# A change to a kernel

A Trainium2 kernel in raw Bass. Each change is traced through the code before it is run; then its result is given, and at the end why.

## The inputs

From the reference program:

~~~python
kernel_name = 'mk_metaformer_d1_conv_nchw512_r4_29a44b'
_drawn_inputs = setup_inputs
def setup_inputs(seed: int=0):
    np.random.seed(seed)
    _w = jnp.asarray
    def _rec_inputs():
        import jax
        import jax.numpy as jnp
        _gk = jax.random.key(seed)
        x = -0.0003482 + 1 * jax.random.normal(jax.random.fold_in(_gk, 1), (4, 128, 24, 24), jnp.float32)
        return x
    x = _rec_inputs()
    def _L0_conv_setup():
        import jax, jax.numpy as jnp
        import numpy as np
        HEADS = 8
        DIM = 128
        SCALE = (DIM // HEADS) ** (-0.5)
        key = jax.random.key(seed)
        k1, k2, k3, k4 = jax.random.split(key, 4)
        B, C, H, W = (4, DIM, 24, 24)
        x = jax.random.normal(k1, (B, C, H, W), dtype=jnp.float32)
        w_qkv = jax.random.normal(k2, (3 * DIM, DIM), dtype=jnp.float32) * DIM ** (-0.5)
        w_out = jax.random.normal(k3, (DIM, DIM), dtype=jnp.float32) * DIM ** (-0.5)
        b_out = jax.random.normal(k4, (DIM,), dtype=jnp.float32) * 0.01
        return {'x': x, 'w_qkv': w_qkv, 'w_out': w_out, 'b_out': b_out}
    _L0_conv_all = _L0_conv_setup()
    _L0_conv_in = {k: v for k, v in _L0_conv_all.items() if k in ('w_qkv', 'w_out', 'b_out')}
    del _L0_conv_all
    def _L0_ffn_setup():
        import jax, jax.numpy as jnp
        import numpy as np
        K = 2
        key = jax.random.key(seed)
        k1, k2, k3, k4 = jax.random.split(key, 4)
        B, L, D, H, E = (8, 256, 128, 256, 16)
        x = jax.random.normal(k1, (B, L, D), dtype=jnp.float32)
        W_gate = jax.random.normal(k2, (D, E), dtype=jnp.float32) * 0.02
        W1 = jax.random.normal(k3, (E, D, H), dtype=jnp.float32) * 0.02
        W2 = jax.random.normal(k4, (E, H, D), dtype=jnp.float32) * 0.02
        return {'x': x, 'W_gate': W_gate, 'W1': W1, 'W2': W2}
    _L0_ffn_all = _L0_ffn_setup()
    _L0_ffn_in = {k: v for k, v in _L0_ffn_all.items() if k in ('W_gate', 'W1', 'W2')}
    del _L0_ffn_all
    return {'x': x, 'L0_conv_w_qkv': _L0_conv_in['w_qkv'], 'L0_conv_w_out': _L0_conv_in['w_out'], 'L0_conv_b_out': _L0_conv_in['b_out'], 'L0_ffn_W_gate': _L0_ffn_in['W_gate'], 'L0_ffn_W1': _L0_ffn_in['W1'], 'L0_ffn_W2': _L0_ffn_in['W2']}
def setup_inputs(seed=0):
    import zlib
    import numpy as np
    out = dict(_drawn_inputs(seed))
    spreads = {}
    factors = {'L0_conv_b_out': 5.786, 'L0_ffn_W_gate': 8.0, 'L0_ffn_W1': 8.0, 'L0_ffn_W2': 8.0}
    for name, (base, spread) in spreads.items():
        noise = np.random.default_rng([zlib.crc32(name.encode()), seed]).standard_normal(out[name].shape)
        drawn = base * np.exp(spread * noise) if base else spread * noise
        out[name] = jnp.asarray(drawn.astype(out[name].dtype))
    for name, factor in factors.items():
        out[name] = (out[name] * factor).astype(out[name].dtype)
    return out
~~~

## The kernel

This version passes the check below.

~~~python
from contextlib import ExitStack
import numpy as np
import concourse.bass as bass
from concourse import mybir
F32 = mybir.dt.float32
BF16 = mybir.dt.bfloat16
I32 = mybir.dt.int32
U32 = mybir.dt.uint32
ALU = mybir.AluOpType
ACT = mybir.ActivationFunctionType
AX = mybir.AxisListType
P = 128
B, C, H, W = 4, 128, 24, 24
HEADS = 8
HD = C // HEADS
SCALE = HD ** -0.5
E = 16
HID = 256
NHALF = HID // P
EPS_C = 1e-6
EPS_T = 1e-5
TOK = B * H * W
TOPK = 2
RG = 4
WP = 32
GT = RG * W
HF = 2
HQ = HEADS // HF
NP = HEADS // 2
GROUPS = [4, 4, 4, 4, 4, 4]
NCH = len(GROUPS)
FIRST = [sum(GROUPS[:k]) for k in range(NCH)]
NGX = max(GROUPS)
CTX = NGX * GT
NBLK = TOK // P
DONE = [0] + [(FIRST[k] + GROUPS[k]) * GT // P for k in range(NCH)]
NBX = max(DONE[k + 1] - DONE[k] for k in range(NCH))
TS = 128
CAP = 2560
IDC, E0C, G0C, DGC, NMC, RSC = (C + i for i in range(6))
RW = C + 6
RA = E + RW
NT = (TOPK * TOK + E * (TS - 1)) // TS
XB = 16
WB = 4
NB = 4
E2 = 2 * E
YROWS = TOPK * TOK
WARM = 6
IN_RANGE = "clamped where the tile table is worked out"
SKIP = 8192
WCOLS = HID + NHALF * C
TLC = E + C
def build(nc, x, w_qkvT, w_out, w_outT, b_out, w_gate, w12, out):
    x_v = x.rearrange("b c h w -> c b (h w)")
    out_v = out.rearrange("b c h w -> c b (h w)")
    slots = nc.dram_tensor("slots", (E * CAP, RW), F32, kind="Internal").ap()
    y_rows = nc.dram_tensor("y_rows", (YROWS, C), F32, kind="Internal").ap()
    ctx = ExitStack()
    with ctx:
        def sb(name, shape, dt=F32):
            return ctx.enter_context(nc.sbuf_tensor(name, shape, dt))
        def sem(name):
            return ctx.enter_context(nc.semaphore(name))
        x_sb = sb("x_sb", [P, TOK])
        xb_sb = sb("xb_sb", [P, TOK])
        o_all = sb("o_all", [P, TOK])
        wT = sb("wT", [P, 3, C])
        wout_sb = sb("wout_sb", [P, C])
        bo = sb("bo", [P, 1])
        wg = sb("wg", [P, E])
        w_sb = sb("w_sb", [P, E, WCOLS])
        id_rows = sb("id_rows", [P, TLC])
        wgc, ident = id_rows[:, 0:E], id_rows[:, E:]
        pj_rows = sb("pj_rows", [P, TLC])
        cmat = sb("cmat", [P, P])
        avg = sb("avg", [P, P])
        tri = sb("tri", [P, P], BF16)
        ones = sb("ones", [P, P], BF16)
        hmask = sb("hmask", [P, HEADS])
        kmask = sb("kmask", [P, HQ])
        hscale = sb("hscale", [P, HF, HQ])
        pmask = sb("pmask", [P, 2])
        iota_e = sb("iota_e", [P, E], U32)
        ebase = sb("ebase", [1, E])
        ebase_b = sb("ebase_b", [1, E], BF16)
        zero_c = sb("zero_c", [P, 1])
        eps_c = sb("eps_c", [P, 1])
        eps_t = sb("eps_t", [P, 1])
        lnv = sb("lnv", [P, CTX])
        lnv2 = sb("lnv2", [P, NBX])
        zeros = sb("zeros", [P, 512], BF16)
        pad_rows = sb("pad_rows", [P, RW])
        sq = [sb(f"sq{i}", [P, CTX]) for i in range(2)]
        rstd = sb("rstd", [P, CTX])
        xn = [sb(f"xn{i}", [P, NGX * RG * WP]) for i in range(2)]
        qs = [sb(f"qs{i}", [P, NGX * RG * WP]) for i in range(2)]
        km = [sb(f"km{i}", [P, HQ, CTX]) for i in range(2)]
        vs = [sb(f"vs{i}", [P, NGX * C]) for i in range(2)]
        NSX = HF * NGX * HQ
        mx = sb("mx", [P, NSX])
        den = sb("den", [P, NSX])
        rden = sb("rden", [P, NSX])
        es = [sb(f"es{i}", [P, NSX * W]) for i in range(2)]
        ex = [sb(f"ex{i}", [P, NSX, WP]) for i in range(2)]
        exT = [sb(f"exT{i}", [P, NSX, WP]) for i in range(2)]
        av0 = sb("av0", [P, CTX])
        trow = sb("trow", [P, NBLK, RA])
        bst = sb("bst", [P, NBX, 6])
        bmv = sb("bmv", [P, NBX, 2])
        m8 = sb("m8", [P, NBX, 8])
        i8 = sb("i8", [P, NBX, 8], U32)
        nb0 = sb("nb0", [P, NBX])
        dm = sb("dm", [P, NBX])
        dmr = sb("dmr", [P, NBX])
        junk = sb("junk", [P, NBX, E])
        esum = sb("esum", [P, NBX])
        e2 = sb("e2", [P, NBX])
        rg = sb("rg", [P, NBX])
        oh = sb("oh", [P, NBLK, TOPK, E], BF16)
        mt = sb("mt", [P, NBX, E], BF16)
        macc = sb("macc", [P, NBX, E], BF16)
        prod = sb("prod", [P, NBX, TOPK, E])
        destf = sb("destf", [P, NBX, TOPK])
        dest = sb("dest", [P, NBLK, TOPK], U32)
        iota_p = sb("iota_p", [P, 1])
        iota_s = sb("iota_s", [P, 1])
        cnt = sb("cnt", [P, 2, E])
        nt_i = sb("nt_i", [P, 2, E], I32)
        nt_f = sb("nt_f", [P, 2, E])
        case_nt = sb("case_nt", [P, 2, E])
        case_row = sb("case_row", [P, 2, E])
        case_cnt = sb("case_cnt", [P, 2, E])
        case_e = sb("case_e", [P, 2, E])
        ct_f = sb("ct_f", [P, E2])
        one_e = sb("one_e", [P, E2])
        facts = sb("facts", [P, 5, E2 + 1])
        mine = sb("mine", [P, E2])
        sums5 = sb("sums5", [P, 5])
        list_row = sb("list_row", [P, 1])
        start = sb("start", [P, 1])
        none = sb("none", [P, 1])
        vals = sb("vals", [P, 3])
        offs_i = sb("offs_i", [P, 2, NT], I32)
        rowoff, woff = offs_i[:, 0, :], offs_i[:, 1, :]
        skip = sb("skip", [P, NT])
        ecol = sb("ecol", [P, NT])
        we = [sb(f"we{i}", [P, WCOLS]) for i in range(WB)]
        xs_all = sb("xs_all", [P, XB, RW])
        xs = [xs_all[:, i, :] for i in range(XB)]
        xq = [sb(f"xq{i}", [P, TS]) for i in range(2)]
        xT = [sb(f"xT{i}", [P, TS]) for i in range(2)]
        hT = [sb(f"hT{i}", [P, NHALF, TS]) for i in range(2)]
        y_sb = [sb(f"y_sb{i}", [P, C]) for i in range(XB)]
        is1 = sb("is1", [P, NB])
        more = sb("more", [P, NB])
        off1 = sb("off1", [P, NB])
        ret = sb("ret", [P, XB], U32)
        gate = sb("gate", [P, XB])
        FB = 4
        YB = [(m, min(m + FB, NBLK)) for m in range(0, NBLK, FB)]
        yk = sb("yk", [P, NBLK, TOPK * C])
        ysum = sb("ysum", [P, NBLK, C])
        tT = o_all
        fin = x_sb
        ps = ctx.enter_context(nc.psum_tensor("ps", [P, 8 * 512], F32))
        def bank(i, n=512, p=P):
            return ps[0:p, i * 512:i * 512 + n]
        XC_Q, VAR_K, S0, POS_B, AV0, V_B, TR_B = 0, 1, 2, 3, 4, 4, 6
        CNT = ps[0:P, 5 * 512:5 * 512 + E2]
        TAB = ps[0:P, 5 * 512 + 128:5 * 512 + 128 + 3 * NT]
        def ct(k):
            return GROUPS[k] * GT
        def cols(k):
            return slice(FIRST[k] * GT, (FIRST[k] + GROUPS[k]) * GT)
        def blocks(k):
            return range(DONE[k], DONE[k + 1])
        def nblk(k):
            return DONE[k + 1] - DONE[k]
        def s_view(k):
            return ps[:, S0 * 512:(S0 + 2) * 512].rearrange("p (f n) -> p f n", f=HF)[:, :, 0:GROUPS[k] * HQ * W] \
                .rearrange("p f (a j) -> p f a j", j=W)
        def pos_view(k):
            return bank(POS_B, nblk(k) * E)
        def av_view(k):
            return ps[:, AV0 * 512:(AV0 + 4) * 512].rearrange("p (r n) -> p r n", r=RG)[:, :, 0:2 * GROUPS[k] * W] \
                .rearrange("p r (a n) -> p r a n", a=2)
        s_cst = sem("s_cst")
        s_cstv = sem("s_cstv")
        s_carrier = sem("s_carrier")
        s_masks = sem("s_masks")
        s_xin = [sem(f"s_xin{i}") for i in range(3)]
        s_wqkv = sem("s_wqkv")
        s_wout = sem("s_wout")
        s_wg = sem("s_wg")
        s_bo = sem("s_bo")
        s_wl = sem("s_wl")
        s_pre = sem("s_pre")
        s_wgc = sem("s_wgc")
        s_wtp = sem("s_wtp")
        s_wt = sem("s_wt")
        s_v = sem("s_v")
        s_xc = sem("s_xc")
        s_sq = sem("s_sq")
        s_var = sem("s_var")
        s_xn = sem("s_xn")
        s_qp = sem("s_qp")
        s_kp = sem("s_kp")
        s_q = sem("s_q")
        s_km = sem("s_km")
        s_vp = sem("s_vp")
        s_vs = sem("s_vs")
        s_s = sem("s_s")
        s_sub = sem("s_sub")
        s_e = sem("s_e")
        s_et = sem("s_et")
        s_av = sem("s_av")
        s_av0 = sem("s_av0")
        s_o = sem("s_o")
        s_xb = sem("s_xb")
        s_lg = sem("s_lg")
        s_tl = sem("s_tl")
        s_m0 = sem("s_m0")
        s_oh = sem("s_oh")
        s_gx = sem("s_gx")
        s_pos = sem("s_pos")
        s_pr = sem("s_pr")
        s_macc = sem("s_macc")
        s_meta = sem("s_meta")
        s_scat = [sem(f"s_scat{i}") for i in range(2)]
        s_cnt = sem("s_cnt")
        s_facts = sem("s_facts")
        s_tabp = sem("s_tabp")
        s_tab = sem("s_tab")
        s_ld = [sem(f"s_ld{i}") for i in range(XB)]
        s_xq = sem("s_xq")
        s_trx = sem("s_trx")
        s_xT = sem("s_xT")
        s_h = sem("s_h")
        s_g = sem("s_g")
        s_is1 = sem("s_is1")
        s_off1 = sem("s_off1")
        s_ret = sem("s_ret")
        s_we = sem("s_we")
        s_yp = sem("s_yp")
        s_y = sem("s_y")
        s_ysc = [sem(f"s_ysc{i}") for i in range(XB)]
        s_yk = [sem(f"s_yk{i}") for i in range(len(YB))]
        s_ys0 = sem("s_ys0")
        s_ys = sem("s_ys")
        s_yt = sem("s_yt")
        s_fin = sem("s_fin")
        s_out = sem("s_out")
        s_rs, s_mx, s_den, s_rden, s_nrm, s_bst, s_bmv, s_rs2, s_m8, s_i8, s_dm, s_rg, s_lnv, s_lnv2, s_mt, s_df = [
            sem(f"s_{k}") for k in (
                "rs", "mx", "den", "rden", "nrm", "bst", "bmv", "rs2", "m8", "i8", "dm", "rg", "lnv", "lnv2", "mt", "df")]
        NCST = 13
        def has(k):
            return 0 <= k < NCH
        XCUT = [0, 576, 1152, TOK]
        def xpiece(k):
            return next(i for i in range(3) if cols(k).stop <= XCUT[i + 1])
        def at(t):
            return t % XB
        def used(t):
            return 16 * (t // XB + 1)
        block = ctx.enter_context(nc.Block())
        @block.sync
        def _(sp):
            sp.dma_start(x_sb[:, 0:576], x_v[:, 0, :]).then_inc(s_xin[0], 16)
            sp.dma_start(wT[:, :, :], w_qkvT.rearrange("c (a o) -> c a o", a=3)).then_inc(s_wqkv, 16)
            sp.dma_start(x_sb[:, 576:1152], x_v[:, 1, :]).then_inc(s_xin[1], 16)
            sp.dma_start(x_sb[:, 1152:].rearrange("c (b n) -> c b n", b=2), x_v[:, 2:, :]).then_inc(s_xin[2], 16)
            sp.wait_ge(s_cstv, 2)
            sp.wait_ge(s_xin[2], 16)
            sp.dma_start(slots.rearrange("(e p) w -> p e w", e=E)[0:TS, :, :],
                         pad_rows[:, :].unsqueeze(1).broadcast_to([P, E, RW])).then_inc(s_pre, 16)
            sp.dma_start(w_sb[:, :, :], w12.rearrange("e d n -> d e n")).then_inc(s_wl, 16)
            early = -(-(TOPK * DONE[NCH - 1] * P - E * (TS - 1)) // TS)
            sp.wait_ge(s_tab, 1)
            sp.wait_ge(s_scat[0], 16 * TOPK * DONE[NCH - 1])
            def load(off, t):
                sp.dma_start(xs[at(t)], slots[bass.DynSlice(off, TS), :]).then_inc(s_ld[at(t)], 16)
            def offsets(t, n):
                return nc.values_load_multi_w_load_instructions(
                    rowoff[0:1, t:t + n], engines=(sp.engine,), min_val=0, max_val=E * CAP - TS,
                    skip_runtime_bounds_check_because=IN_RANGE)[1]
            assert early < XB
            for t0 in range(0, NT, NB):
                n = min(NB, NT - t0)
                for t, off in zip(range(t0, t0 + n), offsets(t0, n)):
                    if t == early:
                        sp.wait_ge(s_scat[1], 16 * TOPK * (NBLK - DONE[NCH - 1]))
                    if t >= XB:
                        sp.wait_ge(s_xq, t - XB + 1)
                        sp.wait_ge(s_ret, t - XB + 1)
                    load(off, t)
            for t in range(NT - XB, NT):
                sp.wait_ge(s_ysc[at(t)], used(t))
            y_v = y_rows.rearrange("(n p k) d -> p n (k d)", k=TOPK, p=P)
            for b, (n0, n1) in enumerate(YB):
                sp.dma_start(yk[:, n0:n1, :], y_v[:, n0:n1, :]).then_inc(s_yk[b], 16)
            for b in range(B):
                sp.wait_ge(s_fin, -(-(b + 1) * (TOK // B) // (FB * P)))
                sp.dma_start(out_v[:, b, :], fin[:, b * (TOK // B):(b + 1) * (TOK // B)]).then_inc(s_out, 16)
            sp.wait_ge(s_out, 16 * B)
        @block.gpsimd
        def _(pool):
            g = nc.gpsimd
            g.memset(ident, 0.0).then_inc(s_cst, 1)
            g.memset(tri[:, :], 0.0).then_inc(s_cst, 1)
            g.memset(hmask[:, :], 1.0).then_inc(s_cst, 1)
            pool.wait_ge(s_cst, 3)
            g.affine_select(out=ident, in_=ident, compare_op=ALU.not_equal, fill=1.0,
                            base=0, pattern=[[-1, P]], channel_multiplier=1).then_inc(s_cst, 1)
            g.affine_select(out=tri[:, :], in_=tri[:, :], compare_op=ALU.is_ge, fill=1.0,
                            base=0, pattern=[[-1, P]], channel_multiplier=1).then_inc(s_cst, 1)
            g.affine_select(out=hmask[:, :], in_=hmask[:, :], compare_op=ALU.is_ge, fill=0.0,
                            base=0, pattern=[[-HD, HEADS]], channel_multiplier=1).then_inc(s_cst, 1)
            pool.wait_ge(s_cst, 6)
            g.affine_select(out=hmask[:, :], in_=hmask[:, :], compare_op=ALU.is_ge, fill=0.0,
                            base=HD - 1, pattern=[[HD, HEADS]], channel_multiplier=-1).then_inc(s_cst, 1)
            exact = dict(allow_small_or_imprecise_dtypes=True)
            g.iota(iota_e[:, :], pattern=[[1, E]], base=0, channel_multiplier=0).then_inc(s_cst, 1)
            g.iota(ebase[:, :], pattern=[[CAP, E]], base=0, channel_multiplier=0, **exact).then_inc(s_cst, 1)
            g.iota(iota_s[:, :], pattern=[[0, 1]], base=0, channel_multiplier=TS, **exact).then_inc(s_cst, 1)
            g.iota(iota_p[:, :], pattern=[[0, 1]], base=0, channel_multiplier=1, **exact).then_inc(s_cst, 1)
            g.iota(trow[:, :, E + IDC], pattern=[[TOPK * P, NBLK]], base=0, channel_multiplier=TOPK, **exact)
            g.iota(case_e[:, :, :], pattern=[[0, 2], [1, E]], base=0, channel_multiplier=0, **exact).then_inc(s_cst, 1)
            g.memset(case_row[:, :, :], 0.0).then_inc(s_cst, 1)
            g.memset(macc[:, :, :], 0.0)
            def with_bias(k):
                pool.wait_ge(s_xin[xpiece(k)], 16)
                g.tensor_scalar(xb_sb[:, cols(k)], x_sb[:, cols(k)], bo[:, 0:1], None, ALU.add).then_inc(s_xb, 1)
            def add_counts(k):
                pool.wait_ge(s_oh, k + 1)
                n = nblk(k)
                if k > 0:
                    pool.wait_ge(s_macc, k)
                g.tensor_tensor(mt[:, 0:n, :], oh[:, DONE[k]:DONE[k + 1], 0, :], oh[:, DONE[k]:DONE[k + 1], 1, :],
                                ALU.add).then_inc(s_mt, 1)
                pool.wait_ge(s_mt, k + 1)
                pool.wait_ge(s_pos, k + 1)
                g.tensor_tensor(macc[:, 0:n, :], macc[:, 0:n, :], mt[:, 0:n, :], ALU.add).then_inc(s_macc, 1)
            def scatter_rows(k):
                pool.wait_ge(s_meta, k + 1)
                pool.sem_inc(s_carrier, 1)
                for b in blocks(k):
                    if b == DONE[k] + 1 and k + 2 < NCH:
                        pool.wait_ge(s_av, k + 3)
                    for j in range(TOPK):
                        g.indirect_dma_start(
                            out=slots[:, :], out_offset=bass.IndirectOffsetOnAxis(ap=dest[:, b, j:j + 1], axis=0),
                            in_=trow[:, b, E:RA], in_offset=None).then_inc(s_scat[k // (NCH - 1)], 16)
            pool.wait_ge(s_bo, 16)
            for k in range(NCH):
                with_bias(k)
            pool.wait_ge(s_pre, 16)
            for k in range(NCH):
                if k + 1 < NCH:
                    add_counts(k)
                scatter_rows(k)
            def scatter_outputs(t):
                b = at(t)
                pool.wait_ge(s_y, t + 1)
                pool.sem_inc(s_carrier, 1)
                g.indirect_dma_start(
                    out=y_rows[:, :], out_offset=bass.IndirectOffsetOnAxis(ap=ret[:, b:b + 1], axis=0),
                    in_=y_sb[b][:, :], in_offset=None,
                    bounds_check=YROWS - 1, oob_is_err=False).then_inc(s_ysc[b], 16)
            for t in range(NT):
                scatter_outputs(t)
        @block.scalar
        def _(act):
            a = nc.scalar
            act.dma_start(wg[:, :], w_gate).then_inc(s_wg, 16)
            act.dma_start(wout_sb[:, :], w_out).then_inc(s_wout, 16)
            act.dma_start(pj_rows[:, E:], w_outT).then_inc(s_wout, 16)
            act.dma_start(bo[:, :], b_out.rearrange("(c a) -> c a", a=1)).then_inc(s_bo, 16)
            act.preload_act_table_set("natural_log_exp_and_others")
            def gate_weights():
                act.wait_ge(s_wtp, 1)
                a.activation(wgc, bank(S0, E), ACT.Copy).then_inc(s_wgc, 1)
                act.wait_ge(s_wtp, 2)
                a.activation(pj_rows[:, 0:E], bank(S0 + 1, E), ACT.Copy).then_inc(s_wt, 1)
            def squares(k, c):
                act.wait_ge(s_xc, k + 1)
                a.activation(sq[c][:, 0:ct(k)], bank(XC_Q, ct(k)), ACT.Square).then_inc(s_sq, 1)
            def channel_rstd(k):
                act.wait_ge(s_var, k + 1)
                if k > 0:
                    act.wait_ge(s_xn, k)
                a.activation(lnv[:, 0:ct(k)], bank(VAR_K, ct(k)), ACT.Ln, bias=eps_c[:, 0:1]).then_inc(s_lnv, 1)
                act.wait_ge(s_lnv, k + 1)
                a.activation(rstd[:, 0:ct(k)], lnv[:, 0:ct(k)], ACT.Exp, scale=-0.5).then_inc(s_rs, 1)
            def queries(k, c):
                n = GROUPS[k] * RG
                act.wait_ge(s_qp, k + 1)
                a.activation(qs[c][:, 0:n * WP].rearrange("p (a w) -> p a w", w=WP)[:, :, 0:W],
                             bank(XC_Q, ct(k)).rearrange("p (a w) -> p a w", w=W), ACT.Copy).then_inc(s_q, 1)
            def masked_keys(k, c):
                act.wait_ge(s_kp, k + 1)
                for hq in range(HQ):
                    last = a.activation(km[c][:, hq, 0:ct(k)], bank(VAR_K, ct(k)), ACT.Identity,
                                        bias=zero_c[:, 0:1], scale=kmask[:, hq:hq + 1])
                last.then_inc(s_km, 1)
            def values(k, c):
                n = GROUPS[k] * C
                act.wait_ge(s_vp, k + 1)
                a.activation(vs[c][:, 0:n], bank(V_B, n), ACT.Copy).then_inc(s_vs, 1)
            def exps(k, c):
                n = HF * GROUPS[k] * HQ
                act.wait_ge(s_sub, k + 1)
                a.activation(ex[c][:, 0:n, 0:W], es[c][:, 0:n * W].rearrange("p (a j) -> p a j", j=W),
                             ACT.Exp).then_inc(s_e, 1)
            def first_heads(k):
                act.wait_ge(s_av, k + 1)
                a.activation(av0[:, 0:ct(k)].rearrange("p (r n) -> p r n", r=RG), av_view(k)[:, :, 0, :], ACT.Identity,
                             bias=zero_c[:, 0:1], scale=pmask[:, 0:1]).then_inc(s_av0, 1)
            def token_rows(k):
                n = nblk(k)
                act.wait_ge(s_lg, k + 1)
                a.activation(trow[:, DONE[k]:DONE[k + 1], 0:TLC],
                             bank(TR_B, n * TLC).rearrange("p (b e) -> p b e", b=n), ACT.Copy).then_inc(s_tl, 1)
            def token_rstd(k):
                n = nblk(k)
                act.wait_ge(s_bmv, k + 1)
                a.activation(lnv2[:, 0:n], bmv[:, 0:n, 1], ACT.Ln, bias=eps_t[:, 0:1]).then_inc(s_lnv2, 1)
                act.wait_ge(s_lnv2, k + 1)
                a.activation(trow[:, DONE[k]:DONE[k + 1], E + RSC], lnv2[:, 0:n], ACT.Exp,
                             scale=-0.5).then_inc(s_rs2, 1)
            def gate_exps(k):
                act.wait_ge(s_m0, k + 1)
                for i, b in enumerate(blocks(k)):
                    a.activation(junk[:, i, :], trow[:, b, 0:E], ACT.Exp, bias=nb0[:, i:i + 1],
                                 scale=trow[:, b, E + RSC:E + RSC + 1], accum_out=esum[:, i:i + 1])
                a.activation(e2[:, 0:nblk(k)], dmr[:, 0:nblk(k)], ACT.Exp).then_inc(s_gx, 1)
            def step(n):
                c, o = n % 2, (n + 1) % 2
                if has(n):
                    squares(n, c)
                if has(n - 1):
                    values(n - 1, o)
                if has(n - 3):
                    token_rstd(n - 3)
                if has(n):
                    channel_rstd(n)
                if n == 0:
                    gate_weights()
                if has(n - 2):
                    first_heads(n - 2)
                if has(n - 1):
                    exps(n - 1, o)
                if has(n - 3):
                    gate_exps(n - 3)
                if has(n):
                    queries(n, c)
                    masked_keys(n, c)
                if has(n - 2):
                    token_rows(n - 2)
            act.wait_ge(s_cst, NCST)
            act.wait_ge(s_cstv, 2)
            for n in range(NCH + 3):
                step(n)
            act.preload_act_table_set("gelu_and_others")
            def normed(t):
                rows = xs[at(t)]
                act.wait_ge(s_ld[at(t)], used(t))
                a.activation(xq[t % 2][:, :], rows[:, 0:C], ACT.Identity, bias=rows[:, NMC:NMC + 1],
                             scale=rows[:, RSC:RSC + 1]).then_inc(s_xq, 1)
            def take_xT(t):
                act.wait_ge(s_we, t + 1)
                act.wait_ge(s_trx, t + 1)
                a.activation(xT[t % 2][:, :], bank(t % 2, TS), ACT.Copy).then_inc(s_xT, 1)
            def gelu(t):
                act.wait_ge(s_h, t + 1)
                a.activation(hT[t % 2][:, :, :].rearrange("p f s -> p (f s)"), bank(2 + t % 2, HID),
                             ACT.Gelu).then_inc(s_g, 1)
            normed(0)
            normed(1)
            take_xT(0)
            normed(2)
            take_xT(1)
            gelu(0)
            for t in range(NT):
                if t + 2 < NT:
                    take_xT(t + 2)
                if t + 3 < NT:
                    normed(t + 3)
                if t + 1 < NT:
                    gelu(t + 1)
        @block.vector
        def _(dve):
            v = nc.vector
            v.memset(zero_c[:, :], 0.0)
            v.memset(eps_c[:, :], EPS_C)
            v.memset(eps_t[:, :], EPS_T)
            v.memset(zeros[:, :], 0.0)
            v.memset(pad_rows[:, :], 0.0).then_inc(s_cstv, 1)
            dve.wait_ge(s_cstv, 1)
            v.memset(pad_rows[:, IDC:IDC + 1], float(SKIP))
            v.memset(avg[:, :], 1.0 / C)
            dve.wait_ge(s_cst, 7)
            for f in range(HF):
                v.tensor_scalar(hscale[:, f, :], hmask[:, f * HQ:(f + 1) * HQ], SCALE, None,
                                ALU.mult).then_inc(s_masks, 1)
            v.tensor_reduce(pmask[:, :], hmask[:, :].rearrange("c (p a) -> c a p", a=2), AX.X,
                            ALU.add).then_inc(s_masks, 1)
            dve.wait_ge(s_masks, 3)
            v.tensor_tensor(kmask[:, :], hscale[:, 0, :], hscale[:, 1, :], ALU.add)
            v.tensor_scalar(cmat[:, :], ident, -1.0 / C, None, ALU.add).then_inc(s_cstv, 1)
            v.memset(ones[:, :], 1.0)
            v.memset(one_e[:, :], 1.0)
            v.memset(facts[:, :, 0:1], 0.0)
            dve.wait_ge(s_cst, NCST)
            v.tensor_copy(ebase_b[:, :], ebase[:, :])
            for c in range(2):
                v.memset(xn[c][:, :].rearrange("p (a w) -> p a w", w=WP)[:, :, W:], 0.0)
                v.memset(qs[c][:, :].rearrange("p (a w) -> p a w", w=WP)[:, :, W:], 0.0)
                v.memset(ex[c][:, :, W:], 0.0)
            def layer_norm(k, c):
                dve.wait_ge(s_rs, k + 1)
                v.tensor_tensor(xn[c][:, 0:GROUPS[k] * P].rearrange("p (g a j) -> p a g j", a=RG, j=WP)[:, :, :, 0:W],
                                bank(XC_Q, ct(k)).rearrange("p (a g j) -> p a g j", a=RG, j=W),
                                rstd[:, 0:ct(k)].rearrange("p (a g j) -> p a g j", a=RG, j=W),
                                ALU.mult).then_inc(s_xn, 1)
            def row_max(k):
                ng = GROUPS[k]
                n = HF * ng * HQ
                dve.wait_ge(s_s, k + 1)
                v.tensor_reduce(mx[:, 0:n].rearrange("p (f a) -> p f a", f=HF), s_view(k), AX.X,
                                ALU.max).then_inc(s_mx, 1)
            def row_less_max(k, c):
                ng = GROUPS[k]
                n = HF * ng * HQ
                dve.wait_ge(s_mx, k + 1)
                v.tensor_tensor(es[c][:, 0:n * W].rearrange("p (f a j) -> p f a j", f=HF, j=W), s_view(k),
                                mx[:, 0:n].rearrange("p (f a) -> p f a", f=HF).unsqueeze(3)
                                .broadcast_to([P, HF, ng * HQ, W]), ALU.subtract).then_inc(s_sub, 1)
            def row_sum(k, c):
                n = HF * GROUPS[k] * HQ
                dve.wait_ge(s_e, k + 1)
                v.tensor_reduce(den[:, 0:n], ex[c][:, 0:n, 0:W], AX.X, ALU.add).then_inc(s_den, 1)
            def row_scale(k):
                n = HF * GROUPS[k] * HQ
                dve.wait_ge(s_den, k + 1)
                v.reciprocal(rden[:, 0:n], den[:, 0:n]).then_inc(s_rden, 1)
            def normalise(k, c):
                n = HF * GROUPS[k] * HQ
                dve.wait_ge(s_rden, k + 1)
                v.tensor_tensor(ex[c][:, 0:n, 0:W], ex[c][:, 0:n, 0:W],
                                rden[:, 0:n].unsqueeze(2).broadcast_to([P, n, W]), ALU.mult).then_inc(s_nrm, 1)
            def turn(k, c):
                n = HF * GROUPS[k] * HQ
                dve.wait_ge(s_nrm, k + 1)
                v.transpose(exT[c][:, 0:n, :].rearrange("p a w -> p (a w)"),
                            ex[c][:, 0:n, :].rearrange("p a w -> p (a w)")).then_inc(s_et, 1)
            def attn_out(k):
                dve.wait_ge(s_av0, k + 1)
                v.scalar_tensor_tensor(o_all[:, cols(k)].rearrange("p (r n) -> p r n", r=RG), av_view(k)[:, :, 1, :],
                                       pmask[:, 1:2], av0[:, 0:ct(k)].rearrange("p (r n) -> p r n", r=RG),
                                       ALU.mult, ALU.add).then_inc(s_o, 1)
            def token_stats(k):
                dve.wait_ge(s_tl, k + 1)
                for i, b in enumerate(blocks(k)):
                    last = v.bn_stats(bst[:, i, :], trow[:, b, E:E + C])
                last.then_inc(s_bst, 1)
                dve.wait_ge(s_bst, k + 1)
                for i in range(nblk(k)):
                    last = v.bn_aggr(bmv[:, i, :], bst[:, i, :])
                last.then_inc(s_bmv, 1)
            def best_values(k):
                dve.wait_ge(s_tl, k + 1)
                for i, b in enumerate(blocks(k)):
                    last = v.max(m8[:, i, :], trow[:, b, 0:E])
                last.then_inc(s_m8, 1)
            def best_experts(k):
                dve.wait_ge(s_m8, k + 1)
                for i, b in enumerate(blocks(k)):
                    last = v.max_index(i8[:, i, :], m8[:, i, :], trow[:, b, 0:E])
                last.then_inc(s_i8, 1)
                v.tensor_tensor(dm[:, 0:nblk(k)], m8[:, 0:nblk(k), 1], m8[:, 0:nblk(k), 0],
                                ALU.subtract).then_inc(s_dm, 1)
            def one_hot(k):
                n = nblk(k)
                dve.wait_ge(s_i8, k + 1)
                v.tensor_tensor(oh[:, DONE[k]:DONE[k + 1], :, :],
                                iota_e[:, :].unsqueeze(1).unsqueeze(1).broadcast_to([P, n, TOPK, E]),
                                i8[:, 0:n, 0:TOPK].unsqueeze(3).broadcast_to([P, n, TOPK, E]),
                                ALU.is_equal).then_inc(s_oh, 1)
                v.tensor_copy(trow[:, DONE[k]:DONE[k + 1], E + E0C], i8[:, 0:n, 0])
            def gate_terms(k):
                n = nblk(k)
                rs2 = trow[:, DONE[k]:DONE[k + 1], E + RSC]
                dve.wait_ge(s_rs2, k + 1)
                dve.wait_ge(s_dm, k + 1)
                v.tensor_tensor(dmr[:, 0:n], dm[:, 0:n], rs2, ALU.mult)
                v.scalar_tensor_tensor(nb0[:, 0:n], m8[:, 0:n, 0], -1.0, rs2, ALU.mult, ALU.mult).then_inc(s_m0, 1)
                v.scalar_tensor_tensor(trow[:, DONE[k]:DONE[k + 1], E + NMC], bmv[:, 0:n, 0], -1.0, rs2, ALU.mult,
                                       ALU.mult)
            def places(k):
                n = nblk(k)
                dve.wait_ge(s_pos, k + 1)
                v.tensor_tensor(prod[:, 0:n, :, :], oh[:, DONE[k]:DONE[k + 1], :, :],
                                pos_view(k).rearrange("p (b e) -> p b e", e=E).unsqueeze(2)
                                .broadcast_to([P, n, TOPK, E]), ALU.mult).then_inc(s_pr, 1)
                dve.wait_ge(s_pr, k + 1)
                v.tensor_reduce(destf[:, 0:n, :], prod[:, 0:n, :, :], AX.X, ALU.add).then_inc(s_df, 1)
            def gates(k):
                n = nblk(k)
                dve.wait_ge(s_gx, k + 1)
                v.reciprocal(rg[:, 0:n], esum[:, 0:n]).then_inc(s_rg, 1)
                dve.wait_ge(s_df, k + 1)
                v.tensor_copy(dest[:, DONE[k]:DONE[k + 1], :], destf[:, 0:n, :])
                dve.wait_ge(s_rg, k + 1)
                v.tensor_copy(trow[:, DONE[k]:DONE[k + 1], E + G0C], rg[:, 0:n])
                v.scalar_tensor_tensor(trow[:, DONE[k]:DONE[k + 1], E + DGC], e2[:, 0:n], -1.0, rg[:, 0:n], ALU.add,
                                       ALU.mult).then_inc(s_meta, 1)
            step_no = [0]
            def then(*steps_of_one_level):
                for ins in steps_of_one_level:
                    ins.then_inc(s_v, 1)
                    step_no[0] += 1
                dve.wait_ge(s_v, step_no[0])
            def tile_list():
                dve.wait_ge(s_cnt, 1)
                cnt_ps = CNT.rearrange("p (a e) -> p a e", a=2)
                then(v.tensor_copy(case_cnt[:, :, :], cnt_ps[:, 1:2, :].broadcast_to([P, 2, E])),
                     v.tensor_copy(nt_i[:, 0, :], cnt_ps[:, 0, :]),
                     v.tensor_scalar(nt_i[:, 1, :], cnt_ps[:, 1, :], float(TS - 1), None, ALU.add))
                then(v.tensor_scalar(nt_i[:, :, :], nt_i[:, :, :], TS.bit_length() - 1, None, ALU.logical_shift_right))
                then(v.tensor_copy(case_nt[:, :, :], nt_i[:, :, :]))
                then(v.tensor_tensor(case_nt[:, 1, :], case_nt[:, 1, :], case_nt[:, 0, :], ALU.subtract),
                     v.tensor_scalar(case_row[:, 1, :], case_nt[:, 0, :], float(TS), None, ALU.mult))
                then(v.tensor_tensor_scan(ct_f[:, :], one_e[:, :], case_nt[:, :, :].rearrange("p a e -> p (a e)"),
                                          0.0, ALU.mult, ALU.add))
                past = facts[:, 0, 1:]
                then(v.tensor_scalar(past, ct_f[:, :], iota_p[:, 0:1], None, ALU.is_le))
                then(v.tensor_tensor(facts[:, 1, 1:], past, case_nt[:, :, :].rearrange("p a e -> p (a e)"), ALU.mult),
                     v.tensor_tensor(mine[:, 1:], past[:, 0:E2 - 1], past[:, 1:], ALU.subtract),
                     v.tensor_scalar(mine[:, 0:1], past[:, 0:1], -1.0, 1.0, ALU.mult, ALU.add))
                then(v.tensor_tensor(facts[:, 2, 1:], mine[:, :], case_cnt[:, :, :].rearrange("p a e -> p (a e)"),
                                     ALU.mult),
                     v.tensor_tensor(facts[:, 3, 1:], mine[:, :], case_row[:, :, :].rearrange("p a e -> p (a e)"),
                                     ALU.mult),
                     v.tensor_tensor(facts[:, 4, 1:], mine[:, :], case_e[:, :, :].rearrange("p a e -> p (a e)"),
                                     ALU.mult))
                then(v.tensor_reduce(sums5[:, :], facts[:, :, :], AX.X, ALU.add))
                case, first, count, row, expert = (sums5[:, k:k + 1] for k in range(5))
                then(v.scalar_tensor_tensor(list_row[:, :], first, -float(TS), iota_s[:, :], ALU.mult, ALU.add),
                     v.tensor_scalar(none[:, :], case, float(E2), float(TS), ALU.is_equal, ALU.mult))
                then(v.tensor_tensor(list_row[:, :], list_row[:, :], row, ALU.add))
                then(v.scalar_tensor_tensor(start[:, :], count, -float(TS), list_row[:, :], ALU.add, ALU.min))
                then(v.tensor_scalar(start[:, :], start[:, :], 0.0, None, ALU.max))
                v.scalar_tensor_tensor(vals[:, 0:1], expert, float(CAP), start[:, :], ALU.mult, ALU.add)
                v.tensor_copy(vals[:, 1:2], expert)
                v.tensor_scalar(vals[:, 2:3], list_row[:, :], start[:, 0:1], none[:, 0:1], ALU.subtract,
                                ALU.add).then_inc(s_facts, 1)
            def step(n):
                c, o = n % 2, (n + 1) % 2
                if has(n - 2):
                    turn(n - 2, c)
                if has(n - 3):
                    best_values(n - 3)
                    token_stats(n - 3)
                    best_experts(n - 3)
                if has(n - 1):
                    row_max(n - 1)
                if has(n - 3):
                    gate_terms(n - 3)
                if has(n - 1):
                    row_less_max(n - 1, o)
                if has(n - 3):
                    one_hot(n - 3)
                if has(n):
                    layer_norm(n, c)
                if has(n - 2):
                    attn_out(n - 2)
                if has(n - 1):
                    row_sum(n - 1, o)
                if n == NCH + 2:
                    tile_list()
                if has(n - 3):
                    places(n - 3)
                if has(n - 1):
                    row_scale(n - 1)
                if has(n - 3):
                    gates(n - 3)
                if has(n - 1):
                    normalise(n - 1, o)
            for n in range(NCH + 3):
                step(n)
            dve.wait_ge(s_tabp, 1)
            v.tensor_copy(rowoff, TAB[:, 0:NT]).then_inc(s_tab, 1)
            v.tensor_scalar(woff, TAB[:, NT:2 * NT], float(WCOLS), None, ALU.mult).then_inc(s_tab, 1)
            v.tensor_copy(ecol[:, :], TAB[:, NT:2 * NT]).then_inc(s_tab, 1)
            v.tensor_scalar(skip[:, :], TAB[:, 2 * NT:], iota_p[:, 0:1], float(SKIP), ALU.is_gt,
                            ALU.mult).then_inc(s_tab, 1)
            dve.wait_ge(s_tab, 4)
            w_flat = w_sb[:, :, :].rearrange("p e n -> p (e n)")
            def expert_offsets(t, n):
                return nc.values_load_multi_w_load_instructions(
                    woff[0:1, t:t + n], engines=(dve.engine,), min_val=0, max_val=(E - 1) * WCOLS,
                    skip_runtime_bounds_check_because=IN_RANGE)[1]
            def weights(t, off):
                v.tensor_copy(we[t % WB][:, :], w_flat[:, bass.ds(off, WCOLS)]).then_inc(s_we, 1)
            def destinations(t, n):
                b = at(t)
                for q in range(n):
                    dve.wait_ge(s_ld[b + q], used(t + q))
                    if t + q >= XB:
                        dve.wait_ge(s_ysc[b + q], used(t + q) - 16)
                rows = xs_all[:, b:b + n, :]
                v.tensor_tensor(is1[:, 0:n], rows[:, :, E0C], ecol[:, t:t + n], ALU.not_equal).then_inc(s_is1, n)
                dve.wait_ge(s_is1, t + n)
                v.tensor_tensor(more[:, 0:n], is1[:, 0:n], rows[:, :, DGC], ALU.mult)
                v.tensor_tensor(off1[:, 0:n], is1[:, 0:n], skip[:, t:t + n], ALU.add).then_inc(s_off1, n)
                dve.wait_ge(s_off1, t + n)
                v.tensor_tensor(gate[:, b:b + n], more[:, 0:n], rows[:, :, G0C], ALU.add)
                v.tensor_tensor(ret[:, b:b + n], off1[:, 0:n], rows[:, :, IDC], ALU.add).then_inc(s_ret, n)
            def gated(t):
                dve.wait_ge(s_yp, t + 1)
                v.tensor_scalar(y_sb[at(t)][:, :], bank(6 + t % 2, C), gate[:, at(t):at(t) + 1], None,
                                ALU.mult).then_inc(s_y, 1)
            dve.wait_ge(s_wl, 16)
            offs = expert_offsets(0, NB)
            for t in range(3):
                weights(t, offs[t])
            destinations(0, NB)
            dve.wait_ge(s_ret, NB)
            for t in range(NT):
                gated(t)
                if t + 3 < NT:
                    if (t + 3) % NB == 0:
                        offs = expert_offsets(t + 3, min(NB, NT - t - 3))
                    weights(t + 3, offs[(t + 3) % NB])
                if t % NB == 0 and t + NB < NT:
                    destinations(t + NB, min(NB, NT - t - NB))
            def both(b, n0, n1):
                dve.wait_ge(s_yk[b], 16)
                v.tensor_tensor(ysum[:, n0:n1, :], yk[:, n0:n1, 0:C], yk[:, n0:n1, C:],
                                ALU.add).then_inc(s_ys0, 1)
                dve.wait_ge(s_ys0, b + 1)
                v.tensor_tensor(ysum[:, n0:n1, :], ysum[:, n0:n1, :], trow[:, n0:n1, E:E + C],
                                ALU.add).then_inc(s_ys, 1)
            def last_copy(b, n0, n1):
                dve.wait_ge(s_yt, b + 1)
                v.tensor_copy(fin[:, n0 * P:n1 * P], ps[:, n0 * P:n1 * P]).then_inc(s_fin, 1)
            both(0, *YB[0])
            for b in range(len(YB)):
                if b + 1 < len(YB):
                    both(b + 1, *YB[b + 1])
                last_copy(b, *YB[b])
        @block.tensor
        def _(pe):
            mm = nc.tensor.matmul
            pe.wait_ge(s_cstv, 1)
            for _ in range(WARM):
                mm(bank(7), zeros[:, 0:P], zeros[:, :], start=True, stop=True)
            pe.wait_ge(s_cst, NCST)
            pe.wait_ge(s_cstv, 2)
            def gate_weights():
                pe.wait_ge(s_wg, 16)
                mm(bank(S0, E), cmat[:, :], wg[:, :], start=True, stop=True).then_inc(s_wtp, 1)
                pe.wait_ge(s_wout, 32)
                pe.wait_ge(s_wgc, 1)
                mm(bank(S0 + 1, E), wout_sb[:, :], wgc, start=True, stop=True).then_inc(s_wtp, 1)
                pe.wait_ge(s_wt, 1)
            def centre(k):
                pe.wait_ge(s_xin[xpiece(k)], 16)
                if k > 0:
                    pe.wait_ge(s_q, k)
                mm(bank(XC_Q, ct(k)), cmat[:, :], x_sb[:, cols(k)], start=True, stop=True).then_inc(s_xc, 1)
            def variance(k, c):
                pe.wait_ge(s_sq, k + 1)
                if k > 0:
                    pe.wait_ge(s_km, k)
                mm(bank(VAR_K, ct(k)), avg[:, :], sq[c][:, 0:ct(k)], start=True, stop=True).then_inc(s_var, 1)
            def xn_cols(k, c):
                return xn[c][:, 0:GROUPS[k] * RG * WP].rearrange("p (a w) -> p a w", w=WP)[:, :, 0:W]
            def query_proj(k, c):
                pe.wait_ge(s_wqkv, 16)
                pe.wait_ge(s_xn, k + 1)
                mm(bank(XC_Q, ct(k)), wT[:, 0, :], xn_cols(k, c), start=True, stop=True).then_inc(s_qp, 1)
            def key_proj(k, c):
                mm(bank(VAR_K, ct(k)), wT[:, 1, :], xn_cols(k, c), start=True, stop=True).then_inc(s_kp, 1)
            def value_rows(k, c):
                if k == 1:
                    pe.wait_ge(s_vs, 1)
                elif k > 1:
                    pe.wait_ge(s_o, k - 1)
                for gr in range(GROUPS[k]):
                    last = mm(ps[:, V_B * 512 + gr * C:V_B * 512 + (gr + 1) * C],
                              xn[c][:, gr * P:(gr + 1) * P], wT[:, 2, :], start=True, stop=True)
                last.then_inc(s_vp, 1)
            def scores(k, c):
                if k > 0:
                    pe.wait_ge(s_sub, k)
                if k > 2:
                    pe.wait_ge(s_pr, k - 2)
                pe.wait_ge(s_q, k + 1)
                pe.wait_ge(s_km, k + 1)
                pe.sem_inc(s_carrier, 1)
                for gr in range(GROUPS[k]):
                    for r in range(RG):
                        row = gr * RG + r
                        for f in range(HF):
                            col = (S0 + f) * 512 + gr * HQ * W
                            last = mm(ps[r * 32:(r + 1) * 32, col:col + HQ * W],
                                      qs[c][f * 64:(f + 1) * 64, row * WP:(row + 1) * WP],
                                      km[c][f * 64:(f + 1) * 64, :, row * W:(row + 1) * W],
                                      start=True, stop=True)
                last.then_inc(s_s, 1)
            def attend(k, c):
                ng = GROUPS[k]
                view = av_view(k)
                pe.wait_ge(s_vs, min(k + 2, NCH))
                if k > 0:
                    pe.wait_ge(s_tl, k)
                    pe.wait_ge(s_o, k)
                pe.wait_ge(s_et, k + 1)
                pe.sem_inc(s_carrier, 1)
                for gr in range(ng):
                    for p in range(NP):
                        for r in range(RG):
                            a0 = (2 * p // HQ) * ng * HQ + gr * HQ + 2 * p % HQ
                            out_ap = view[p * 32:(p + 1) * 32, r, :, gr * W:(gr + 1) * W]
                            last = mm(out_ap, vs[c][r * 32:(r + 1) * 32, gr * C + p * 32:gr * C + (p + 1) * 32],
                                      exT[c][r * 32:(r + 1) * 32, a0:a0 + 2, 0:W], start=True, stop=True)
                last.then_inc(s_av, 1)
            def token_major(k):
                pe.wait_ge(s_o, k + 1)
                pe.wait_ge(s_xb, k + 1)
                for i, b in enumerate(blocks(k)):
                    dst = ps[:, TR_B * 512 + i * TLC:TR_B * 512 + (i + 1) * TLC]
                    mm(dst, o_all[:, b * P:(b + 1) * P], pj_rows[:, :], start=True, stop=False)
                    last = mm(dst, xb_sb[:, b * P:(b + 1) * P], id_rows[:, :], start=False, stop=True)
                last.then_inc(s_lg, 1)
            def places(k):
                n = nblk(k)
                pos = pos_view(k)
                pe.wait_ge(s_oh, k + 1)
                pe.wait_ge(s_sub, min(k + 3, NCH))
                if k > 0:
                    pe.wait_ge(s_macc, k)
                pe.sem_inc(s_carrier, 1)
                mm(pos, ones[0:1, :], ebase_b[0:1, :].unsqueeze(1).broadcast_to([1, n, E]), start=True, stop=False)
                if k > 0:
                    for i in range(NBX):
                        mm(pos, ones[:, :], macc[:, i, :].unsqueeze(1).broadcast_to([P, n, E]), start=False, stop=False)
                for i, b in enumerate(blocks(k)):
                    if i + 1 < n:
                        for j in range(TOPK):
                            mm(pos[:, (i + 1) * E:], ones[:, :],
                               oh[:, b, j, :].unsqueeze(1).broadcast_to([P, n - i - 1, E]), start=False, stop=False)
                for j in range(TOPK):
                    last = mm(pos, tri[:, :], oh[:, DONE[k]:DONE[k + 1], j, :], start=False, stop=(j == TOPK - 1))
                last.then_inc(s_pos, 1)
            def counts():
                k = NCH - 1
                pe.wait_ge(s_oh, NCH)
                pe.wait_ge(s_macc, k)
                pe.wait_ge(s_o, NCH)
                for i in range(NBX):
                    mm(CNT[:, 0:E], ones[:, :], macc[:, i, :], start=(i == 0), stop=(i == NBX - 1))
                for i in range(NBX):
                    mm(CNT[:, E:], ones[:, :], macc[:, i, :], start=(i == 0), stop=False)
                for b in blocks(k):
                    for j in range(TOPK):
                        last = mm(CNT[:, E:], ones[:, :], oh[:, b, j, :], start=False,
                                  stop=(b == NBLK - 1 and j == TOPK - 1))
                last.then_inc(s_cnt, 1)
            def step(n):
                c, o = n % 2, (n + 1) % 2
                if has(n):
                    variance(n, c)
                if n == 0:
                    gate_weights()
                if has(n - 2):
                    attend(n - 2, c)
                if n == NCH + 2:
                    counts()
                if has(n - 3):
                    places(n - 3)
                if has(n):
                    query_proj(n, c)
                    key_proj(n, c)
                if has(n - 2):
                    token_major(n - 2)
                if has(n + 1):
                    centre(n + 1)
                if has(n):
                    value_rows(n, c)
                    scores(n, c)
            centre(0)
            for n in range(NCH + 3):
                step(n)
            pe.wait_ge(s_facts, 1)
            for k in range(3):
                last = mm(TAB[:, k * NT:(k + 1) * NT], vals[0:NT, k:k + 1].broadcast_to([NT, P]),
                          ident[0:NT, 0:NT], start=True, stop=True)
            last.then_inc(s_tabp, 1)
            def rows_T(t):
                pe.wait_ge(s_xq, t + 1)
                nc.tensor.transpose(bank(t % 2, TS), xq[t % 2][:, :], ident).then_inc(s_trx, 1)
            def hidden(t):
                pe.wait_ge(s_xT, t + 1)
                for f in range(NHALF):
                    last = mm(ps[:, (2 + t % 2) * 512 + f * TS:(2 + t % 2) * 512 + (f + 1) * TS],
                              we[t % WB][:, f * P:(f + 1) * P], xT[t % 2][:, :], start=True, stop=True)
                last.then_inc(s_h, 1)
            def outputs(t):
                if t == NT - 1:
                    pe.wait_ge(s_y, NT - 2)
                pe.wait_ge(s_g, t + 1)
                for f in range(NHALF):
                    last = mm(bank(6 + t % 2, C), hT[t % 2][:, f, :],
                              we[t % WB][:, HID + f * C:HID + (f + 1) * C], start=(f == 0), stop=(f == NHALF - 1))
                last.then_inc(s_yp, 1)
            rows_T(0)
            rows_T(1)
            hidden(0)
            for t in range(NT):
                if t + 2 < NT:
                    rows_T(t + 2)
                if t + 1 < NT:
                    hidden(t + 1)
                outputs(t)
            pe.wait_ge(s_y, NT)
            for b, (n0, n1) in enumerate(YB):
                pe.wait_ge(s_ys, b + 1)
                for m in range(n0, n1):
                    last = nc.tensor.transpose(ps[:, m * P:(m + 1) * P], ysum[:, m, :], ident)
                last.then_inc(s_yt, 1)
_INS = ["x", "w_qkvT", "w_out", "w_outT", "b_out", "w_gate", "w12"]
def kernel(**inputs):
    import concourse.bacc as bacc
    from concourse.bass_utils import run_bass_kernel_spmd
    w1, w2 = inputs["L0_ffn_W1"], inputs["L0_ffn_W2"]
    halves = np.asarray(w2).reshape(E, NHALF, P, C).transpose(0, 2, 1, 3).reshape(E, P, NHALF * C)
    laid = {
        "x": inputs["x"],
        "w_qkvT": np.asarray(inputs["L0_conv_w_qkv"]).T,
        "w_out": inputs["L0_conv_w_out"],
        "w_outT": np.asarray(inputs["L0_conv_w_out"]).T,
        "b_out": inputs["L0_conv_b_out"],
        "w_gate": inputs["L0_ffn_W_gate"],
        "w12": np.concatenate([np.asarray(w1), halves], axis=2),
    }
    nc = bacc.Bacc("TRN2", target_bir_lowering=False, num_devices=1)
    arrays, args = {}, []
    for name in _INS:
        a = np.ascontiguousarray(laid[name])
        arrays[f"in_{name}"] = a
        args.append(nc.dram_tensor(f"in_{name}", a.shape, mybir.dt.from_np(a.dtype), kind="ExternalInput").ap())
    out = nc.dram_tensor("out_x", (B, C, H, W), F32, kind="ExternalOutput").ap()
    build(nc, *args, out)
    r = run_bass_kernel_spmd(nc, [arrays], core_ids=[0])
    return r.results[0]["out_x"]
~~~

## The check

Each version is built for the chip and then run in the instruction-level simulator with its race detector on. The run must end, and the outputs must be finite and agree with the reference within bounds. A version can fail by a data race, a semaphore race, a deadlock, NaN or inf, wrong values, a read of memory that it has not written, or a refusal by the build. The simulator fills memory that was never written with NaN and refuses most reads of bytes that still belong to an earlier tile.

## Change 1, to the kernel above

~~~diff
--- before.py
+++ after.py
@@ -724,16 +724,16 @@
                                 ALU.mult).then_inc(s_y, 1)
             dve.wait_ge(s_wl, 16)
             offs = expert_offsets(0, NB)
-            for t in range(3):
+            for t in range(NB):
                 weights(t, offs[t])
             destinations(0, NB)
             dve.wait_ge(s_ret, NB)
             for t in range(NT):
                 gated(t)
-                if t + 3 < NT:
-                    if (t + 3) % NB == 0:
-                        offs = expert_offsets(t + 3, min(NB, NT - t - 3))
-                    weights(t + 3, offs[(t + 3) % NB])
+                if t + WB < NT:
+                    if t % NB == 0:
+                        offs = expert_offsets(t + WB, min(NB, NT - t - WB))
+                    weights(t + WB, offs[t % NB])
                 if t % NB == 0 and t + NB < NT:
                     destinations(t + NB, min(NB, NT - t - NB))
             def both(b, n0, n1):
~~~

### Trace

1. The single hunk, on the vector queue. The prologue loop goes from `range(3)` to `range(NB)`, so `weights(0..3)` run before tile 0's `gated`. In the main loop the prefetch goes from `t + 3` to `t + WB`, the offsets reload moves from `(t + 3) % NB == 0` to `t % NB == 0`, and the index becomes `offs[t % NB]`. Touched: `we[0..3]`, `offs` registers, `woff`, semaphore `s_we`.

2. Sizes. TOK = 4·576 = 2304, NT = (4608 + 16·127)//128 = 6640//128 = 51. WB = NB = 4. `we[t % WB]` has slots 0 to 3.

3. Offsets indexing. `expert_offsets(0, 4)` gives tiles 0 to 3; the prologue uses all four. At t=0: `t % NB == 0`, load tiles 4 to 7, `weights(4, offs[0])`. t=1: `weights(5, offs[1])`. t=3: `weights(7, offs[3])`. t=4: loads 8 to 11. At t=44: min(4, 51-48) = 3, tiles 48 to 50. t=46: `weights(50, offs[2])`. t=47: 51 < 51 is false, stop. Every tile receives its own expert's offset, and the slice `woff[0:1, t:t+n]` ends at 51, within NT.

4. Count of `s_we`: 4 + 47 = 51 increments, one per tile in order. ScalarE's `take_xT(t)` waits `s_we >= t + 1`, which is reached when weights(t) is done.

5. Does the overwrite of `we[t % 4]` by weights(t+4) come after the reads of tile t? The readers are `hidden(t)`, reading `we[t % WB][:, f * P:...]`, and `outputs(t)`, reading columns from HID on. `gated(t)` waits `s_yp >= t + 1`, and `outputs(t)` puts `last.then_inc(s_yp, 1)` on its final matmul. Matmuls start and complete in program order on TensorE, so `s_yp = t + 1` means both output matmuls of t are complete, as is `hidden(t)`, issued earlier. The wait sits on the vector queue before weights(t+4). For t=0: weights(4) writes slot 0 after `s_yp >= 1`. Closed at the tightest distance: slot t is exactly the one just released.

6. Could PE prefetch LDWEIGHTS from `we` too early? `we` is the stationary operand in `hidden` and the moving one in `outputs`. `hidden(t+4)` waits `s_xT >= t + 5`, incremented by `take_xT(t+4)` after `s_we >= t + 5`. The chain we → s_we → ACT → s_xT → PE orders the write first. `outputs(t+4)` follows in the same queue, and also waits `s_g`, which is after `s_h`. Closed.

7. Does the shorter lead make a cycle? In the PE trip t: `rows_T(t+2)`, `hidden(t+1)`, `outputs(t)`. `outputs(t)` needs weights up to t+1 (through `hidden(t+1)`), and in ACT trip t `take_xT(t+2)` comes before `gelu(t+1)`, so ACT holds weights t+2 before producing `s_g` for t+1. `outputs(t)` needs `gelu(t)`, which follows `take_xT(t+1)`, needing weights t+1. DVE before `gated(t)` has issued weights up to t+3. So the requirement t+1 is met by t+3; the prefetch has in fact grown by one tile, not shrunk.

8. Prologue: weights(3) waits only on `s_wl` and in-queue order; slot 3 is untouched earlier. `destinations(0, 4)` waits on `s_ld`, whose loads depend on `s_tab` and scatters, not on `s_we`. No cycle.

9. Middle trip t=12: `gated(12)`, load offsets 16 to 19, weights(16), then `destinations(16, 4)`. That waits `s_ld` for 16 to 19 and `s_ysc[0..3] >= 16`. The loads of 16 to 19 need `s_xq >= t - 15`, up to 4, and `s_ret >= 4`, met. `s_ysc` for tiles 0 to 3 needs `s_y` up to 4, already issued. Unchanged by the edit.

10. Register question: does reloading `offs` overwrite values still needed? At t=0, all four old offsets were used by the prologue instructions issued before it. In the passing order the reload likewise fell after the last use. Each group is fully consumed before the next: offs[3] at t=3, reload at t=4. The number of reloads is 1 at the start plus t=0,4,...,44 = 12, so 13; previously 1 + (t=1,5,...,45) 12. Equal register use.

11. Reads of `woff` follow `dve.wait_ge(s_tab, 4)`. Each copy's operands and shapes stay as before; both sides of the copy are SBUF starting at partition 0.

12. Same-engine neighbours: `gated(t)` reads PSUM and `gate`, writes `y_sb`; the following `weights` touches `we` and `w_sb` only. Disjoint.

13. Weighing. The riskiest access is weights(t+4) overwriting slot t directly after `gated(t)` issues; `dve.wait_ge(s_yp, t + 1)` together with TensorE's in-order completion closes it. No fault found; a pass is forecast.

Verdict before the run: it passes the check (chance of passing: 94 in 100).

### Result

The version failed with a data race.

~~~text
PsumBankConflict: PSUM bank conflict (core 0): PE WRITE(ps) and the earlier DVE READ(ps) both use PSUM bank 6, partitions 0-31, and nothing orders them: the earlier instruction is DVE instruction #252 and engine PE is only synchronized with DVE instructions through #246.
Prior Instruction I-1961 : DVE TensorScalarPtr wait:S[s_yp]>=1 out=[dt.float32@y_sb0_set:[[128, 128], [1, 128]]] in=[dt.float32@ps_set+3072:[[4096, 128], [1, 128]], dt.float32@gate_set:[[16, 128], [1, 1]]] op0=AluOpType.mult reverse0=False op1=AluOpType.bypass reverse1=False apply_transpose=False is_tensor_scalar_addr=False is_scalar_tensor_tensor=False is_tensor_tensor_scan=False negate_second_output=False  update:S[s_y]++1
Current Instruction I-3509 :  PE Matmult wait:S[s_g]>=3 out=[dt.float32@ps_set+3072:[[4096, 128], [1, 128]]] in=[dt.float32@we2_set+256:[[512, 128], [1, 128]], dt.float32@hT0_set:[[256, 128], [1, 128]]] start_tensor_calc=True stop_tensor_calc=False tile_size=(128, 128) tile_position=(0, 0) 
~~~

## Trying a fix

The PE write is `outputs(2)` (`s_g` >= 3) into bank 6. The earlier DVE read is `gated(0)` (`s_yp` >= 1) from that bank. Before the change, `hidden(3)`, issued ahead of `outputs(2)`, waited for `s_xT` >= 4; `take_xT(3)` waited for `s_we` >= 4, and `weights(3)` stood behind `gated(0)`. Prologue `range(NB)` puts `weights(3)` before `gated(0)`. Prefetch `t + WB` does the same at every distance: `weights(t + 3)` now follows only `gated(t - 1)`, so banks 6 and 7 both lose their release. The printed guard covers only `NT - 1`. With the two banks of `bank(6 + t % 2, C)` kept, a repair must order `gated(t - 2)` before `outputs(t)`, here by `s_y` >= `t - 1` for every `t` above 1. Waiting in `outputs` keeps the longer prefetch and generalises that guard.

~~~diff
--- before.py
+++ after.py
@@ -911,6 +911,6 @@
                 last.then_inc(s_h, 1)
             def outputs(t):
-                if t == NT - 1:
-                    pe.wait_ge(s_y, NT - 2)
+                if t > 1:
+                    pe.wait_ge(s_y, t - 1)
                 pe.wait_ge(s_g, t + 1)
                 for f in range(NHALF):
~~~

`s_y` rises once per `gated`, so `t - 1` covers `gated(t - 2)`, the last reader of the bank; at `t = 50` it is the old 49. No count changes. The new risk is a cycle, but `gated(t - 2)` needs only `outputs(t - 2)` and work already demanded by the old `s_we` chain. The `xT`, `xq`, `hT` and hidden-bank reuses rest on ACT and PE order, not on the lost edge. A pass is likely. Chance of passing: 95 in 100.

The patched version passed the check.

The pass confirms that `s_y` at `t - 1` orders the two uses of each bank and makes no cycle in the simulator; the patched version was not run on a chip. It cures the fault and keeps the whole prefetch. The wait asks for no more than the bank's last reader. The same wait placed before `hidden(t + 1)` would also mend it, but would hold that matmul back without need.

## Why change 1 failed

A 32-partition quadrant of a PSUM bank may be rewritten only after its last reader on another engine is known to be done; `s_g` orders `hT`, not that read. Before the change, PE learned of the read from `s_we`, through `take_xT` and `s_xT`. The Trainium skill's PSUM page states that hardware does not arbitrate such a pair: it raises an error, and colliding reads mostly return wrong data. Whether this pair overlaps there was not run.

The trace in hindsight. Step 12 is true but too narrow: "`gated(t)` reads PSUM and `gate`, writes `y_sb`; the following `weights` touches `we` and `w_sb` only. Disjoint." It compared vector-queue neighbours and never asked which PE write next reuses that PSUM bank.

Step 6 followed `s_we` only as protection for `we`, and step 7 noted that "the prefetch has in fact grown by one tile" but treated this only as a deadlock question. Step 13 therefore named the wrong riskiest access, and its "No fault found" was false.

The printed code showed it: two banks in `bank(6 + t % 2, C)`, and a wait on `s_y` in `outputs` only under `if t == NT - 1`, the one tile with no `hidden(t+1)` before it. The patched version gives every tile from 2 on the wait that this line gave the last one. The arithmetic on slots, offsets and `s_we` in steps 2 to 4 holds.

To carry over. When a prefetch is moved earlier on a queue, list every buffer reuse on other engines that its semaphore ordered indirectly, PSUM banks included, and recheck the reuse distance against the new lead. A special wait for the last tile hints that earlier tiles rely on such a chain.
